# A change to a kernel

A Trainium2 kernel in Tile for eight cores. Each change is traced through the code before it is run; then its result is given, and at the end why.

## The inputs

From the reference program:

~~~python
kernel_name = 'mk_adaln_d1_jaxref_r8_597daf'
~~~

The reference program's inputs, by name, type and shape, before any split over the cores:

~~~text
L0_attn_x: bfloat16 [4, 512, 128]
L0_attn_emb_weight: bfloat16 [32, 16]
L0_attn_qkv_w: bfloat16 [3072, 128]
L0_attn_o_w: bfloat16 [128, 1024]
L0_ffn_router_w: bfloat16 [160, 128]
L0_ffn_expert_bias: bfloat16 [160]
L0_ffn_w_gate: bfloat16 [160, 64, 128]
L0_ffn_w_down: bfloat16 [160, 128, 64]
L0_ffn_w_gate_shared: bfloat16 [64, 128]
L0_ffn_w_down_shared: bfloat16 [128, 64]
L0_c: bfloat16 [4, 128]
L0_wmod: bfloat16 [128, 768]
~~~

## The kernel

This version passes the check below.

~~~python
import numpy as np
import ml_dtypes
from concourse import mybir
import concourse.bass as bass
BF = mybir.dt.bfloat16
F32 = mybir.dt.float32
I32 = mybir.dt.int32
AF = mybir.ActivationFunctionType
OP = mybir.AluOpType
AX = mybir.AxisListType
OKSUM = 128 * 32 + 16 * 512
LOWS = [0, 1, 2, 3, 4, 5, 6, 7, 8, 12, 16, 23, 32, 46, 64, 91]
def input_shard_spec():
    return {
        "L0_attn_x": (("core_a", "core_b"), None, None),
        "L0_c": (("core_a", "core_b"), None),
    }
def _bucket(rel):
    a = abs(rel)
    b = max(k for k in range(16) if LOWS[k] <= a)
    return b + (16 if rel > 0 else 0)
def _bias_select():
    d = np.zeros((2, 32, 512), np.float32)
    for half, s in ((0, 1), (1, -1)):
        far = 31 if s > 0 else 15
        for n in range(511):
            d[half, _bucket(s * (255 - n)), n] += 1.0
            d[half, far, n] -= 1.0
    return d
def kernel(tc, ins, outs):
    nc = tc.nc
    bf16 = ml_dtypes.bfloat16
    eye = np.eye(128, dtype=np.float32)
    c_sel = nc.inline_tensor(_bias_select().astype(bf16), name="c_sel")
    c_perm = nc.inline_tensor(np.stack([np.concatenate([eye[::-1], eye], 1), np.concatenate([eye, eye[::-1]], 1)]).astype(bf16), name="c_perm")
    c_eye = nc.inline_tensor(eye.astype(bf16), name="c_eye")
    c_selx = nc.inline_tensor(np.repeat(eye[0:32, 0:32], 64, axis=1).astype(bf16), name="c_selx")
    c_eye32 = nc.inline_tensor(eye, name="c_eye32")
    x = ins["L0_attn_x"]
    cv = ins["L0_c"]
    wmod = ins["L0_wmod"]
    qkv = ins["L0_attn_qkv_w"]
    o_w = ins["L0_attn_o_w"]
    emb = ins["L0_attn_emb_weight"]
    rw = ins["L0_ffn_router_w"]
    eb = ins["L0_ffn_expert_bias"]
    wg = ins["L0_ffn_w_gate"].rearrange("e i h -> (e i) h")
    wd = ins["L0_ffn_w_down"]
    wgs = ins["L0_ffn_w_gate_shared"]
    wds = ins["L0_ffn_w_down_shared"]
    b_dram = nc.dram_tensor("b_scr", [16, 512], F32)
    e_dram = nc.dram_tensor("e_scr", [16, 512], BF)
    c_dram = [nc.dram_tensor(f"c_scr{t}", [160, 128], BF) for t in range(2)]
    from contextlib import ExitStack
    ET = mybir.EngineType
    with ExitStack() as st:
        cst = st.enter_context(tc.sbuf_pool(name="cst", bufs=1))
        wrk = st.enter_context(tc.sbuf_pool(name="wrk", bufs=3))
        prg = st.enter_context(tc.sbuf_pool(name="prg", bufs=6))
        srg = st.enter_context(tc.sbuf_pool(name="srg", bufs=20))
        big = st.enter_context(tc.psum_pool(name="big", bufs=2))
        st.enter_context(tc.manual_schedule(engines={ET.PE, ET.Activation, ET.DVE, ET.Pool, ET.SP}))
        st_a = ExitStack()
        epl = st_a.enter_context(tc.sbuf_pool(name="epl", bufs=1))
        pp = st.enter_context(tc.psum_pool(name="pp", bufs=1))
        wup = cst.tile([128, 512], BF, name="wup")
        nc.vector.memset(wup[:], 0.0)
        pe_half = nc.tensor.snap(nc.tensor.partition_id() % 2)
        xt = cst.tile([128, 4, 128], BF, name="xt")
        nc.sync.dma_start(out=xt[:], in_=x[0].rearrange("(a p) d -> p a d", p=128))
        cT = cst.tile([128, 1], BF, name="cT")
        nc.scalar.dma_start(out=cT[:], in_=cv.rearrange("o d -> d o"))
        nc.scalar.preload_act_table_set("natural_log_exp_and_others")
        sel = cst.tile([32, 2, 512], BF, name="sel")
        nc.gpsimd.dma_start(out=sel[:], in_=c_sel.rearrange("o p f -> p o f"))
        em = cst.tile([32, 16], BF, name="em")
        nc.gpsimd.dma_start(out=em[:], in_=emb[:, :])
        p_half = nc.gpsimd.snap(nc.gpsimd.partition_id() % 2)
        perm = cst.tile([128, 256], BF, name="perm")
        nc.gpsimd.dma_start(out=perm[:], in_=c_perm[bass.ds(p_half, 1), :, :].rearrange("o p f -> p (o f)"))
        wm = cst.tile([128, 768], BF, name="wm")
        nc.sync.dma_start(out=wm[:], in_=wmod[:, :])
        wq = cst.tile([128, 3072], BF, name="wq")
        for j in range(3):
            nc.sync.dma_start_transpose(out=wq[:, 1024 * j:1024 * j + 1024].unsqueeze(1), in_=qkv[1024 * j:1024 * j + 1024, :])
        wgT = cst.tile([128, 10240], BF, name="wgT")
        wdD = cst.tile([128, 20480], BF, name="wdD")
        owT = cst.tile([128, 8, 128], BF, name="owT")
        rwT = cst.tile([128, 160], BF, name="rwT")
        wgsT = cst.tile([128, 64], BF, name="wgsT")
        xres = cst.tile([128, 2, 128], BF, name="xres")
        def fuse_wd(eng, k):
            o = 1 if k >= 8 else 0
            blk = wdD[64:128, 2048 * k:2048 * k + 2048].rearrange("p (k r) -> p k r", r=256)
            eng.tensor_copy(blk[:, :, o:o + 128], blk[:, :, o + 127:o + 255])
        def wd_ap(p):
            c = 256 * p + (1 if p >= 64 else 0)
            return wdD[:, c:c + 128]
        def warm(pool, tag, n):
            wps = pool.tile([128, 512], F32, name="wps", tag=tag)
            for _ in range(n):
                nc.tensor.matmul(wps[:], lhsT=wup[:, 0:128], rhs=wup[:], start=True, stop=True)
        one_k = cst.tile([1, 128], BF, name="one_k")
        one_c = cst.tile([128, 1], F32, name="one_c")
        madd = cst.tile([128, 4], F32, name="madd")
        V = cst.tile([128, 4, 16, 65], BF, name="V")
        nc.vector.memset(one_k[:], 1.0)
        eps = cst.tile([128, 1], F32, name="eps")
        nc.vector.memset(eps[:], 1e-5)
        nhalf = cst.tile([128, 4], F32, name="nhalf")
        nc.vector.memset(nhalf[:], -0.5)
        nc.vector.memset(one_c[:], 1.0)
        nc.vector.memset(madd[:], 0.0)
        nc.vector.memset(madd[:, 1::2], 1.0)
        nc.vector.memset(V[:, :, :, 64:65], 1.0)
        cex = cst.tile([128, 1], F32, name="cex")
        crec = cst.tile([128, 1], F32, name="crec")
        sc32 = cst.tile([128, 1], F32, name="sc32")
        schl = cst.tile([128, 2], BF, name="schl")
        schl_b = cst.tile([128, 2, 128], BF, name="schl_b")
        modg = cst.tile([128, 2, 128], F32, name="modg")
        gsgn = cst.tile([128, 2, 128], F32, name="gsgn")
        gate = cst.tile([128, 2, 128], F32, name="gate")
        modc = cst.tile([128, 4], F32, name="modc")
        st1 = cst.tile([128, 4, 6], F32, name="st1")
        mv1 = cst.tile([128, 4, 2], F32, name="mv1")
        rs1 = cst.tile([128, 4], F32, name="rs1")
        xn = cst.tile([128, 4, 128], BF, name="xn")
        hT = cst.tile([128, 512], BF, name="hT")
        hTq = cst.tile([128, 256], BF, name="hTq")
        warm(big, "big", 3)
        e_ps = pp.tile([16, 512], F32, name="e_ps", tag="a")
        nc.tensor.matmul(e_ps[:], lhsT=em[:], rhs=sel[:, bass.ds(pe_half, 1), :].rearrange("p o f -> p (o f)"), start=True, stop=True)
        warm(big, "big", 1)
        e_sb = cst.tile([16, 512], BF, name="e_sb")
        nc.scalar.activation(cex[:], cT[:], AF.Exp, scale=-1.0)
        for a in range(4):
            nc.vector.bn_stats(st1[:, a, :], xt[:, a, :])
        for a in range(4):
            nc.vector.bn_aggr(mv1[:, a, :], st1[:, a, :])
        nc.vector.tensor_scalar(cex[:], cex[:], 1.0, None, OP.add)
        nc.vector.reciprocal(crec[:], cex[:])
        nc.vector.tensor_mul(sc32[:], cT[:], crec[:])
        nc.vector.tensor_copy(schl[:, 0:1], sc32[:])
        nc.vector.tensor_sub(schl[:, 1:2], sc32[:], schl[:, 0:1])
        nc.scalar.activation(rs1[:], mv1[:, :, 1], AF.Ln, bias=eps[:])
        nc.scalar.activation(rs1[:], rs1[:], AF.Exp, scale=-0.5)
        nc.scalar.activation(e_sb[:], e_ps[:], AF.Exp)
        nc.gpsimd.dma_start(out=e_dram[:, :], in_=e_sb[:])
        nc.gpsimd.tensor_scalar(schl_b[:], schl[:].unsqueeze(2).to_broadcast([128, 2, 128]), 2.0, None, OP.mult)
        modc_ps = pp.tile([128, 4], F32, name="modc_ps", tag="k")
        for n, j in enumerate((0, 1, 3, 4)):
            for z in range(2):
                nc.tensor.matmul(modc_ps[:, n:n + 1], lhsT=wm[:, 128 * j:128 * j + 128], rhs=schl[:, z:z + 1], start=(z == 0), stop=(z == 1))
        warm(big, "big", 1)
        wps = big.tile([128, 512], F32, name="wps", tag="big")
        nc.tensor.matmul(wps[:, 0:256], lhsT=wup[:, 0:128], rhs=wup[:, 0:256], start=True, stop=True)
        nmr = cst.tile([128, 1], F32, name="nmr")
        nc.vector.tensor_scalar(nmr[:], mv1[:, 3, 0:1], rs1[:, 3:4], -1.0, OP.mult, OP.mult)
        for a in range(3):
            nc.vector.tensor_scalar(xn[:, a, :], xt[:, a, :], mv1[:, a, 0:1], rs1[:, a:a + 1], OP.subtract, OP.mult)
        nc.scalar.activation(xn[:, 3, :], xt[:, 3, :], AF.Identity, scale=rs1[:, 3:4], bias=nmr[:])
        nc.vector.tensor_add(modc[:], modc_ps[:], madd[:])
        hq_ps = pp.tile([128, 256], F32, name="hq_ps", tag="q")
        h_ps = [pp.tile([128, 256], F32, name=f"h_ps{z}", tag="va"[z]) for z in range(2)]
        for a in range(4):
            xa = xn[:, bass.ds(pe_half * (3 - 2 * a) + a, 1), :].rearrange("p o d -> p (o d)")
            if a < 2:
                nc.tensor.matmul(hq_ps[:, 128 * a:128 * a + 128], lhsT=xa, rhs=perm[:, 128:256], start=True, stop=True)
            nc.tensor.matmul(h_ps[a // 2][:, 128 * (a % 2):128 * (a % 2) + 128], lhsT=xa, rhs=perm[:, 0:128], start=True, stop=True)
        warm(big, "big", 1)
        nc.scalar.activation(hTq[:], hq_ps[:], AF.Identity, scale=modc[:, 1:2], bias=modc[:, 0:1])
        for z in range(2):
            nc.vector.tensor_scalar(hT[:, 256 * z:256 * z + 256], h_ps[z][:], modc[:, 1:2], modc[:, 0:1], OP.mult, OP.add)
        idn = cst.tile([128, 128], BF, name="idn")
        nc.sync.dma_start(out=idn[:], in_=c_eye[:, :])
        idn32 = cst.tile([128, 128], F32, name="idn32")
        nc.sync.dma_start(out=idn32[:], in_=c_eye32[:, :])
        ebias = cst.tile([1, 160], BF, name="ebias")
        nc.sync.dma_start(out=ebias[:], in_=eb[:].unsqueeze(0))
        wds_n = cst.tile([128, 64], BF, name="wds_n")
        nc.sync.dma_start(out=wds_n[:], in_=wds[:, :])
        selx = cst.tile([32, 32, 64], BF, name="selx")
        nc.sync.dma_start(out=selx[:].rearrange("p e i -> p (e i)"), in_=c_selx[:, :])
        E = epl.tile([128, 16, 384], BF, name="E")
        base = e_dram[:, :]
        for g in range(4):
            src = bass.AP(base.tensor, 4 * g * 512, [[1, 128], [512, 4], [1, 384]])
            nc.sync.dma_start(out=E[:, 4 * g:4 * g + 4, :], in_=src)
        nc.sync.dma_start_transpose(out=owT[:], in_=o_w[:, :])
        s_half = nc.sync.snap(nc.sync.partition_id() % 2)
        nc.sync.dma_start_transpose(out=rwT[:].unsqueeze(1), in_=rw[:, :])
        nc.sync.dma_start_transpose(out=wgsT[:].unsqueeze(1), in_=wgs[:, :])
        for t in range(2):
            nc.sync.dma_start(out=xres[:, t, :], in_=x[0, bass.ds(s_half * (384 - 256 * t) + 128 * t, 128), :])
        nc.sync.dma_start_transpose(out=wgT[:].unsqueeze(1), in_=wg[:, :])
        wd_flat = wd[:, :, :]
        def load_wd(c, n):
            nc.sync.dma_start_transpose(
                out=wdD[:, c:c + n].unsqueeze(1),
                in_=bass.AP(wd_flat.tensor, 64 * (c - (c == 16384)), [[64, n], [1, 128]]))
        load_wd(0, 8192)
        load_wd(8192, 5120)
        load_wd(13312, 3072)
        QT = cst.tile([128, 8, 256], BF, name="QT")
        KT = cst.tile([128, 8, 512], BF, name="KT")
        aT = cst.tile([128, 8, 2, 128], BF, name="aT")
        rec = cst.tile([128, 8, 2, 2, 1], F32, name="rec")
        Pt, Av, As, Tp, Sp = {}, {}, {}, {}, {}
        ORD = [(1, 0, 2, 3), (2, 1, 0, 3)]
        def evac(eng, out, in_):
            if eng is nc.scalar:
                nc.scalar.activation(out, in_, AF.Copy)
            else:
                eng.tensor_copy(out, in_)
        def proj_q(p, eng=nc.vector):
            q_ps = pp.tile([128, 256], F32, name="q_ps", tag="v" if p == 1 else "q")
            nc.tensor.matmul(q_ps[:], lhsT=wq[:, 128 * p:128 * p + 128], rhs=hTq[:], start=True, stop=True)
            evac(eng, QT[:, p, :], q_ps[:])
        def proj_k(p):
            k_ps = pp.tile([128, 512], F32, name="k_ps", tag="k")
            nc.tensor.matmul(k_ps[:], lhsT=wq[:, 1024 + 128 * p:1024 + 128 * p + 128], rhs=hT[:], start=True, stop=True)
            nc.vector.tensor_copy(KT[:, p, :], k_ps[:])
        def proj_v(a, g, eng, tag="v"):
            v_ps = pp.tile([128, 8, 64], F32, name="v_ps", tag=tag)
            nc.tensor.matmul(v_ps[:], lhsT=hT[:, 128 * a:128 * a + 128], rhs=wq[:, 2048 + 512 * g:2048 + 512 * g + 512], start=True, stop=True)
            pend.append((eng, V[:, a, 8 * g:8 * g + 8, 0:64], v_ps[:]))
        pend = []
        def evac_v():
            while pend:
                evac(*pend.pop(0))
        def scores(i, slots=range(4)):
            t, p = divmod(i, 8)
            if i not in Sp:
                Sp[i] = big.tile([128, 2, 4, 128], F32, name="s_ps", tag="big")
                Pt[i] = prg.tile([128, 2, 4, 128], BF, name="P", tag="p2")
            for s_ in slots:
                ka = ORD[t][s_]
                for h in range(2):
                    nc.tensor.matmul(
                        Sp[i][:, h, s_, :],
                        lhsT=KT[64 * h:64 * h + 64, p, 128 * ka:128 * ka + 128],
                        rhs=QT[64 * h:64 * h + 64, p, 128 * t:128 * t + 128], start=True, stop=True)
        def expo(i, a=0, b=4):
            nc.scalar.activation(Pt[i][:, :, a:b, :], Sp[i][:, :, a:b, :], AF.Exp, scale=0.125)
        def emul(i):
            t, p = divmod(i, 8)
            P = Pt[i]
            Eb = E[:, 2 * p:2 * p + 2, :].rearrange("p h (s q) -> p h s q", q=128)
            if i < 5:
                nc.gpsimd.tensor_mul(P[:, :, 0:2, :], P[:, :, 0:2, :], Eb[:, :, 0:2, :])
            elif t == 0:
                nc.gpsimd.tensor_mul(P[:, :, 0, :], P[:, :, 0, :], Eb[:, :, 0, :])
            else:
                nc.gpsimd.tensor_mul(P[:, :, 0, :], P[:, :, 0, :], Eb[:, :, 0, :])
        def emul_v(i):
            t, p = divmod(i, 8)
            P = Pt[i]
            Eb = E[:, 2 * p:2 * p + 2, :].rearrange("p h (s q) -> p h s q", q=128)
            b = 3 if t else 2
            nc.vector.tensor_mul(P[:, :, 1:b, :], P[:, :, 1:b, :], Eb[:, :, 1:b, :])
        def av_mm(i):
            t, p = divmod(i, 8)
            P = Pt[i]
            avb = pp.tile([128, 512], F32, name="av", tag="v" if i >= 8 and i % 2 else "a")
            av = avb[:, 0:130].rearrange("p (h d) -> p h d", h=2)
            Av[i] = av
            if i >= 5:
                nc.tensor.matmul(avb[:, 256:512], lhsT=wup[:, 0:128], rhs=wup[:, 0:256], start=True, stop=True)
            for h in range(2):
                for n, s_ in enumerate((3, 2, 1, 0)):
                    nc.tensor.matmul(av[:, h, :], lhsT=P[:, h, s_, :], rhs=V[:, ORD[t][s_], 2 * p + h, :], start=(n == 0), stop=(n == 3))
        def norm(i):
            t, p = divmod(i, 8)
            av = Av[i]
            nc.vector.reciprocal(rec[:, p, t], av[:, :, 64:65])
            As[i] = wrk.tile([128, 2, 64], BF, name="a_sb")
            nc.vector.tensor_mul(As[i][:], av[:, :, 0:64], rec[:, p, t].to_broadcast([128, 2, 64]))
        def transp_mm(i, a_sb):
            t_ps = pp.tile([128, 128], F32, name="t_ps", tag="q")
            nc.tensor.matmul(t_ps[:], lhsT=a_sb[:].rearrange("p h d -> p (h d)"), rhs=perm[:, 128:256], start=True, stop=True)
            Tp[i] = t_ps
        def transp_evac(i, eng):
            t, p = divmod(i, 8)
            evac(eng, aT[:, p, t, :], Tp[i][:])
        rga = cst.tile([128, 128], F32, name="rga")
        xdg = cst.tile([128, 2, 128], F32, name="xdg")
        rw32 = cst.tile([128, 160], F32, name="rw32")
        wdsT = cst.tile([64, 128], BF, name="wdsT")
        cntE = cst.tile([16, 1], F32, name="cntE")
        ejk = cst.tile([16, 512], BF, name="ejk")
        lok = cst.tile([128, 32], F32, name="lok")
        cnt = cst.tile([128, 1], F32, name="cnt")
        okf = cst.tile([1, 1], I32, name="okf")
        att, xps, lgp, cbp, acc, Su, Ct = {}, {}, {}, {}, {}, {}, {}
        def gates():
            modg_ps = pp.tile([128, 2, 128], F32, name="modg_ps", tag="a")
            for n, j in enumerate((2, 5)):
                for z in range(2):
                    nc.tensor.matmul(modg_ps[:, n, :], lhsT=schl_b[:, z, :], rhs=wm[:, 128 * j:128 * j + 128], start=(z == 0), stop=(z == 1))
            nc.scalar.activation(modg[:], modg_ps[:], AF.Copy)
        def gate_ops(k, z):
            if z == 0:
                nc.gpsimd.tensor_scalar(gsgn[:, k, :], modg[:, k, :], 0.0, -0.5, OP.is_ge, OP.add)
            if z == 1:
                nc.gpsimd.tensor_mul(gate[:, k, :], modg[:, k, :], gsgn[:, k, :])
            if z == 2:
                nc.gpsimd.tensor_scalar(gate[:, k, :], gate[:, k, :], 0.25, 2.0, OP.max, OP.mult)
            if z == 3:
                nc.gpsimd.tensor_mul(gate[:, k, :], gate[:, k, :], gsgn[:, k, :])
        def aside(i):
            if i in (1, 2, 3):
                gate_ops(0, i - 1)
            if i == 6:
                nc.scalar.activation(rga[:], gate[:, 0, :], AF.Ln, scale=0.25)
                nc.scalar.activation(rga[:], rga[:], AF.Exp, scale=-1.0)
            if i == 7:
                gate_ops(0, 3)
            if i == 8:
                nc.gpsimd.tensor_mul(rga[:], rga[:], gsgn[:, 0, :])
            if i == 9:
                nc.gpsimd.tensor_mul(xdg[:], xres[:], rga[:].unsqueeze(1).to_broadcast([128, 2, 128]))
            if i == 10:
                nc.gpsimd.tensor_copy(rw32[:], rwT[:])
            if i == 8:
                ds_ps = pp.tile([64, 128], BF, name="ds_ps", tag="k")
                nc.tensor.transpose(ds_ps[:], wds_n[:], idn[:])
                nc.vector.tensor_copy(wdsT[:], ds_ps[:])
        x1 = cst.tile([128, 2, 128], F32, name="x1")
        st2 = cst.tile([128, 2, 6], F32, name="st2")
        mv2 = cst.tile([128, 2, 2], F32, name="mv2")
        rs2 = cst.tile([128, 2], F32, name="rs2")
        xn2 = cst.tile([128, 2, 128], F32, name="xn2")
        hhi = cst.tile([128, 2, 128], BF, name="hhi")
        hfu = cst.tile([128, 2, 128], F32, name="hfu")
        prb = cst.tile([128, 2, 160], F32, name="prb")
        prz = cst.tile([128, 2, 160], F32, name="prz")
        msk = prz
        mx8 = cst.tile([128, 2, 8], F32, name="mx8")
        sm = cst.tile([128, 2], F32, name="sm")
        rsm = cst.tile([128, 2], F32, name="rsm")
        cmb = cst.tile([128, 2, 160], BF, name="cmb")
        cbT = cst.tile([128, 2, 128], BF, name="cbT")
        cb0 = cst.tile([32, 2, 128], BF, name="cb0")
        ssh = cst.tile([64, 2, 128], BF, name="ssh")
        xsh = cst.tile([128, 2, 128], F32, name="xsh")
        yt = hfu
        NS = 16
        def ptile(shape, dt, name):
            return pp.tile(shape, dt, name=name, tag="k")
        def oproj(t, ps):
            if t not in att:
                att[t] = pp.tile([128, 128], F32, name=f"att{t}", tag="ka"[t])
            for p in ps:
                nc.tensor.matmul(att[t][:], lhsT=aT[:, p, t, :], rhs=owT[:, p, :], start=(p == 0), stop=False)
            if 7 in ps:
                nc.tensor.matmul(att[t][:], lhsT=idn32[:], rhs=xdg[:, t, :], start=False, stop=True)
        def x1_stage(t):
            nc.vector.tensor_mul(x1[:, t, :], att[t][:], gate[:, 0, :])
            nc.vector.bn_stats(st2[:, t, :], x1[:, t, :])
            nc.vector.bn_aggr(mv2[:, t, :], st2[:, t, :])
        def rstd(t, eng):
            r = rs2[:, t:t + 1]
            if eng is nc.scalar:
                nc.scalar.activation(r, mv2[:, t, 1:2], AF.Ln, bias=eps[:])
                nc.scalar.activation(r, r, AF.Exp, scale=-0.5)
            else:
                nc.gpsimd.tensor_scalar(r, mv2[:, t, 1:2], 1e-5, None, OP.add)
                nc.gpsimd.tensor_tensor(r, r, nhalf[:, 0:1], OP.pow)
        def xn_stage(t):
            nc.vector.tensor_scalar(xn2[:, t, :], x1[:, t, :], mv2[:, t, 0:1], rs2[:, t:t + 1], OP.subtract, OP.mult)
        def x2_mm(t):
            xps[t] = ptile([128, 128], F32, f"x2_ps{t}")
            nc.tensor.transpose(xps[t][:], xn2[:, t, :], idn32[:])
        def x2_evac(t):
            nc.vector.tensor_scalar(hfu[:, t, :], xps[t][:], modc[:, 3:4], modc[:, 2:3], OP.mult, OP.add)
            nc.vector.tensor_copy(hhi[:, t, :], hfu[:, t, :])
        def lg_mm(t):
            lgp[t] = ptile([128, 160], F32, f"lg_ps{t}")
            nc.tensor.matmul(lgp[t][:], lhsT=one_k[:], rhs=ebias[:], start=True, stop=False)
            nc.tensor.matmul(lgp[t][:], lhsT=hfu[:, t, :], rhs=rw32[:], start=False, stop=True)
        def lg_post(t):
            nc.vector.max(mx8[:, t, :], lgp[t][:])
            nc.vector.match_replace(prz[:, t, :], mx8[:, t, :], lgp[t][:], -3.0e38)
        def mask(t):
            nc.vector.tensor_scalar(msk[:, t, :], prz[:, t, :], -2.9e38, None, OP.is_le)
        def probs(t):
            nc.scalar.activation(prb[:, t, :], lgp[t][:], AF.Tanh, scale=0.5)
        def cmb_vec(t):
            nc.vector.scalar_tensor_tensor(cmb[:, t, :], prb[:, t, :], 1.0, msk[:, t, :], OP.add, OP.mult, accum_out=sm[:, t:t + 1])
        def cmb_mm(t):
            cbp[t] = ptile([128, 2, 128], BF, f"cb_ps{t}")
            nc.tensor.transpose(cbp[t][:, 0, :], cmb[:, t, 2 * NS:160], idn[:])
            nc.tensor.transpose(cbp[t][0:32, 1, :], cmb[:, t, 0:2 * NS], idn[:])
        def cb_evac(t, eng=nc.gpsimd):
            nc.vector.tensor_copy(cbT[:, t, :], cbp[t][:, 0, :])
            eng.dma_start(out=bass.AP(c_dram[t][:, :].tensor, 0, [[128, 64], [8192, 2], [1, 128]]), in_=cbT[:, t, :])
            nc.vector.tensor_copy(cb0[:, t, :], cbp[t][0:32, 1, :])
            if t == 1:
                nc.gpsimd.dma_start(out=bass.AP(c_dram[t][:, :].tensor, 128 * 128, [[128, 16], [2048, 2], [1, 128]]), in_=cb0[:, t, :])
        def fetch(t, c):
            C = crg.tile([128, 16, 128], BF, name="C", tag="c4")
            Ct[t, c] = C
            for par in range(2):
                off = par * 8192 + (c - 1) * 2048 if c else 16384 + par * 2048
                src = bass.AP(c_dram[t][:, :].tensor, off, [[0, 64], [128, 16], [1, 128]])
                nc.sync.dma_start(out=C[64 * par:64 * par + 64, :, :], in_=src)
        Ups = {}
        def silu(t, g):
            nc.scalar.activation(Su[t, g][:], Ups[t, g][:], AF.Silu)
        def up(t, g, act=True):
            Su[t, g] = srg.tile([128, 8, 128], BF, name="S", tag="s2")
            u_ps = big.tile([128, 8, 128], F32, name="u_ps", tag="big")
            Ups[t, g] = u_ps
            for j in range(8):
                p = 8 * g + j
                nc.tensor.matmul(u_ps[:, j, :], lhsT=wgT[:, 128 * p:128 * p + 128], rhs=hhi[:, t, :], start=True, stop=True)
            if act:
                silu(t, g)
        csp = {}
        def pick(t, g):
            for z in range(2):
                cs_ps = pp.tile([128, 4, 128], F32, name="cs_ps", tag="qv"[z])
                csp[t, g, z] = cs_ps
                for j in range(4):
                    p = 8 * g + 4 * z + j
                    nc.tensor.matmul(cs_ps[:, j, :], lhsT=selx[:, 2 * p:2 * p + 2, :], rhs=cb0[:, t, :], start=True, stop=True)
        def weigh(t, g, zs=range(2)):
            S = Su[t, g]
            if t == 0 and 8 * g < NS:
                if (t, g, 0) not in csp:
                    pick(t, g)
                for z in zs:
                    cs_ps = csp[t, g, z]
                    nc.vector.tensor_mul(S[:, 4 * z:4 * z + 4, :], S[:, 4 * z:4 * z + 4, :], cs_ps[:])
            else:
                o = 8 * (g % 2)
                nc.vector.tensor_mul(S[:], S[:], Ct[t, g // 2][:, o:o + 8, :])
        def down(t, g):
            if g == 0:
                acc[t] = pp.tile([128, 128], F32, name=f"acc{t}", tag="ak"[t])
            for j in range(8):
                p = 8 * g + j
                nc.tensor.matmul(acc[t][:], lhsT=Su[t, g][:, j, :], rhs=wd_ap(p), start=(p == 0), stop=(p == 79))
        sps = {}
        def shared_up():
            sh_ps = ptile([64, 2, 128], F32, "sh_ps")
            nc.tensor.matmul(sh_ps[:], lhsT=wgsT[:], rhs=hhi[:], start=True, stop=True)
            nc.scalar.activation(ssh[:], sh_ps[:], AF.Silu)
        def shared_down():
            sps[0] = ptile([128, 2, 128], F32, "os_ps")
            for t in range(2):
                nc.tensor.matmul(sps[0][:, t, :], lhsT=ssh[:, t, :], rhs=wdsT[:], start=True, stop=True)
        def shared_add():
            nc.vector.tensor_mul(xsh[:], sps[0][:], gate[:, 1:2, :].to_broadcast([128, 2, 128]))
            nc.gpsimd.tensor_add(xsh[:], xsh[:], x1[:])
            nc.vector.tensor_scalar(rsm[:], sm[:], 2e-9, 0.4, OP.add, OP.mult)
            nc.vector.reciprocal(rsm[:], rsm[:])
        def finish(t):
            nc.vector.scalar_tensor_tensor(yt[:, t, :], acc[t][:], rsm[:, t:t + 1], gate[:, 1, :], OP.mult, OP.mult)
            nc.vector.tensor_add(yn[:, t, :], yt[:, t, :], xsh[:, t, :])
        def interleave(yout):
            for par in range(2):
                z_ps = pp.tile([128, 128], F32, name="z_ps", tag="qv"[par])
                for t in range(2):
                    nc.tensor.matmul(z_ps[64 * t:64 * t + 64, :], lhsT=idn[:, par::2], rhs=yn[:, t, :], start=True, stop=True)
                evac((nc.vector, nc.scalar)[par], yout[:, par, :], z_ps[:])
        def range_check(k):
            if k == 0:
                nc.vector.tensor_scalar(ejk[:], e_sb[:], 1e-10, None, OP.is_ge)
                nc.vector.scalar_tensor_tensor(ejk[:], e_sb[:], 1e10, ejk[:], OP.is_le, OP.mult, accum_out=cntE[:])
                recf = rec[:].rearrange("p a b c o -> p (a b c o)")
                nc.vector.tensor_scalar(lok[:], recf, 1e-30, None, OP.is_ge)
                nc.vector.scalar_tensor_tensor(lok[:], recf, 1e20, lok[:], OP.is_le, OP.mult, accum_out=cnt[:])
            else:
                ok_ps = ptile([1, 1], F32, "ok_ps")
                nc.tensor.matmul(ok_ps[:], lhsT=cnt[:], rhs=one_c[:], start=True, stop=False)
                nc.tensor.matmul(ok_ps[:], lhsT=cntE[:], rhs=one_c[0:16, :], start=False, stop=True)
                nc.vector.tensor_copy(okf[:], ok_ps[:])
        proj_q(0, nc.scalar)
        for z in range(2):
            k_ps = pp.tile([128, 256], F32, name="k_ps", tag="ka"[z])
            nc.tensor.matmul(k_ps[:], lhsT=wq[:, 1024:1152], rhs=hT[:, 256 * z:256 * z + 256], start=True, stop=True)
            nc.vector.tensor_copy(KT[:, 0, 256 * z:256 * z + 256], k_ps[:])
        proj_q(1)
        scores(0)
        expo(0)
        proj_k(1)
        proj_v(0, 0, nc.scalar, "a")
        proj_v(1, 0, nc.scalar)
        evac_v()
        emul(0)
        for i in range(16):
            if i > 0:
                expo(i)
            evac_v()
            if 4 <= i:
                transp_evac(i - 4, nc.vector)
            if i + 1 < 16:
                scores(i + 1)
            if i < 6:
                proj_k(i + 2)
                proj_q(i + 2)
            if i >= 6:
                emul_v(i - 1)
            if i == 14:
                lg_mm(0)
            if i == 11:
                oproj(0, range(8))
                x1_stage(0)
            if i == 0:
                gates()
            if i >= 2:
                av_mm(i - 2)
                if i == 13:
                    x2_mm(0)
                    x2_evac(0)
                if i == 14:
                    lg_post(0)
                    mask(0)
                if i == 15:
                    up(0, 0, False)
                norm(i - 2)
            if i >= 3:
                transp_mm(i - 3, As[i - 3])
            if i < 6:
                proj_v((2, 3, 0, 1, 2, 3)[i], (0, 0, 1, 1, 1, 1)[i], nc.vector if i == 0 else nc.scalar)
            if i > 0:
                emul(i)
            aside(i)
            if i == 12:
                rstd(0, nc.scalar)
                xn_stage(0)
        A, B = 0, 1
        nc.scalar.preload_act_table_set("silu_and_others")
        probs(0)
        silu(A, 0)
        up(A, 1)
        cmb_vec(0)
        transp_evac(12, nc.vector)
        av_mm(14)
        emul_v(15)
        norm(14)
        cmb_mm(0)
        transp_mm(13, As[13])
        for z in range(4):
            gate_ops(1, z)
        cb_evac(0)
        transp_evac(13, nc.vector)
        up(A, 2)
        av_mm(15)
        norm(15)
        transp_mm(14, As[14])
        transp_evac(14, nc.vector)
        fuse_wd(nc.gpsimd, 0)
        up(A, 3)
        transp_mm(15, As[15])
        transp_evac(15, nc.vector)
        oproj(1, range(7))
        range_check(0)
        up(A, 4)
        oproj(1, [7])
        x1_stage(1)
        st_a.close()
        crg = st.enter_context(tc.sbuf_pool(name="crg", bufs=6, reuse_waits="tile"))
        y = cst.tile([128, 2, 128], BF, name="y")
        yn = cst.tile([128, 2, 128], BF, name="yn")
        y2 = cst.tile([128, 2, 128], BF, name="y2")
        rstd(1, nc.gpsimd)
        for k in range(1, 5):
            fuse_wd(nc.gpsimd, k)
        for c in range(1, 5):
            fetch(A, c)
        up(A, 5)
        weigh(A, 0, [0])
        range_check(1)
        xn_stage(1)
        weigh(A, 0, [1])
        up(A, 6)
        up(A, 7)
        x2_mm(1)
        x2_evac(1)
        down(A, 0)
        lg_mm(1)
        probs(1)
        lg_post(1)
        up(A, 8)
        mask(1)
        cmb_vec(1)
        up(A, 9)
        pick(A, 1)
        cmb_mm(1)
        cb_evac(1, nc.sync)
        for k in range(5, 8):
            fuse_wd(nc.gpsimd, k)
        load_wd(16384, 4096)
        for c in range(5):
            fetch(B, c)
        for k in range(8, 10):
            fuse_wd(nc.gpsimd, k)
        ops = {"u": up, "w": weigh, "d": down, "p": pick}
        seq = ("wA1 uB0 s0 wA2 wA3 uB1 dA1 s1 dA2 wA4 uB2 dA3 s2 wA5 uB3 dA4 wA6 uB4 dA5 wA7 uB5 dA6 uB6 dA7 wA8 uB7 wA9 uB8 dA8 wB0 uB9 dB0 wB1 dA9 dB1 "
               "wB2 wB3 dB2 wB4 dB3 wB5 dB4 wB6 dB5 wB7 dB6 wB8 dB7 wB9 dB8 f0 dB9 f1")
        for w in seq.split():
            if w[0] in ops:
                ops[w[0]]("AB".index(w[1]), int(w[2]))
            elif w[0] == "s":
                (shared_up, shared_down, shared_add)[int(w[1])]()
            else:
                finish(int(w[1]))
        interleave(y)
        okv = nc.values_load(okf[0:1, 0:1], min_val=0, max_val=16384)
        with tc.If(okv < OKSUM):
            eb_ps = ptile([16, 512], F32, "eb_ps")
            nc.tensor.matmul(eb_ps[:], lhsT=em[:], rhs=sel[:, bass.ds(pe_half, 1), :].rearrange("p o f -> p (o f)"), start=True, stop=True)
            eb_sb = prg.tile([16, 512], F32, name="eb_sb", tag="p2")
            nc.vector.tensor_copy(eb_sb[:, 0:512], eb_ps[:])
            nc.sync.dma_start(out=b_dram[:, :], in_=eb_sb[:, 0:512])
            bbase = b_dram[:, :]
            for p in range(8):
                a_sb = [wrk.tile([128, 2, 64], BF, name="a_sb") for _ in range(2)]
                for h in range(2):
                    B = prg.tile([128, 512], F32, name="B", tag="p2")
                    nc.sync.dma_start(out=B[:, 0:384], in_=bass.AP(bbase.tensor, (2 * p + h) * 512, [[1, 128], [1, 384]]))
                    for qt in range(2):
                        f_ps = pp.tile([128, 512], F32, name="f_ps", tag="v")
                        nc.tensor.matmul(f_ps[:], lhsT=QT[64 * h:64 * h + 64, p, 128 * qt:128 * qt + 128], rhs=KT[64 * h:64 * h + 64, p, :], start=True, stop=True)
                        sf = prg.tile([128, 512], F32, name="sf", tag="p2")
                        nc.vector.tensor_scalar(sf[:, 0:512], f_ps[:], 0.125, None, OP.mult)
                        for a in range(2 + qt):
                            o = 128 * (1 - a + qt)
                            nc.vector.tensor_add(sf[:, 128 * a:128 * a + 128], sf[:, 128 * a:128 * a + 128], B[:, o:o + 128])
                        mxr = wrk.tile([128, 1], F32, name="mxr")
                        nc.vector.reduce_max(mxr[:], sf[:, 0:512], axis=AX.X)
                        nc.vector.tensor_scalar(mxr[:], mxr[:], -1.0, None, OP.mult)
                        lsum = wrk.tile([128, 1], F32, name="lsum")
                        pf = prg.tile([128, 1024], BF, name="pf", tag="p2")
                        nc.scalar.activation(pf[:, 0:512], sf[:, 0:512], AF.Exp, bias=mxr[:], accum_out=lsum[:])
                        nc.vector.reciprocal(lsum[:], lsum[:])
                        tp_ps = ptile([128, 512], BF, "tp_ps")
                        for a in range(4):
                            nc.tensor.transpose(tp_ps[:, 128 * a:128 * a + 128], pf[:, 128 * a:128 * a + 128], idn[:])
                        nc.vector.tensor_copy(pf[:, 512:1024], tp_ps[:])
                        fo_ps = pp.tile([128, 64], F32, name="fo_ps", tag="a")
                        for a in range(4):
                            nc.tensor.matmul(fo_ps[:], lhsT=pf[:, 512 + 128 * a:640 + 128 * a], rhs=V[:, a, 2 * p + h, 0:64], start=(a == 0), stop=(a == 3))
                        nc.vector.tensor_scalar(a_sb[qt][:, h, :], fo_ps[:], lsum[:], None, OP.mult)
                for qt in range(2):
                    transp_mm(8 * qt + p, a_sb[qt])
                    transp_evac(8 * qt + p, nc.vector)
            att.clear()
            for t in range(2):
                oproj(t, range(8))
                x1_stage(t)
                rstd(t, nc.gpsimd)
                xn_stage(t)
                x2_mm(t)
                x2_evac(t)
                lg_mm(t)
                lg_post(t)
                mask(t)
                probs(t)
                cmb_vec(t)
                cmb_mm(t)
                cb_evac(t)
            shared_up()
            shared_down()
            shared_add()
            for t in range(2):
                for g in range(10):
                    if g % 2 == 0 and (t == 1 or 8 * g >= NS):
                        fetch(t, g // 2)
                    csp.clear()
                    up(t, g)
                    weigh(t, g)
                    down(t, g)
            for t in range(2):
                finish(t)
            interleave(y2)
            nc.gpsimd.tensor_copy(y[:], y2[:])
        every = cst.tile([128, 8, 256], BF, name="every")
        half = [every[64 * t:64 * t + 64] for t in range(2)]
        with tc.collective(replica_groups=[list(range(8))], shared_outs=[every[:]], sems=2) as cc:
            for t in range(2):
                cc.remote_dma_broadcast_einops(half[t], y[64 * t:64 * t + 64].rearrange("p t d -> p (t d)"), remote_sem=cc.sems[t], repeat="R p f -> S p R f")
            for t in range(2):
                cc.wait_inc(cc.sems[t], 16, acquire=[half[t]])
        for t in range(2):
            for k, eng in enumerate((nc.sync, nc.scalar)):
                dst = bass.AP(outs[0][:, :, :].tensor, 128 * (128 * t + k * (384 - 256 * t)), [[256, 64], [512 * 128, 4], [1, 256]])
                eng.dma_start(out=dst, in_=every[64 * t:64 * t + 64, k::2, :])
~~~

## The check

Each version is built for the chip and then run in the instruction-level simulator with its race detector on. The run must end, and the outputs must be finite and agree with the reference within bounds. A version can fail by a data race, a semaphore race, a deadlock, NaN or inf, wrong values, a read of memory that it has not written, or a refusal by the build. The simulator fills memory that was never written with NaN and refuses most reads of bytes that still belong to an earlier tile. Tile gives a tile its slot at its first write; tiles of one tag take their slots in the order in which the code first writes them, while other ready work may be reordered; a deadlock over slots is found when the kernel is built.

## Change 1, to the kernel above

~~~diff
--- before.py
+++ after.py
@@ -498,9 +498,9 @@
                 transp_evac(i - 4, nc.vector)
             if i + 1 < 16:
                 scores(i + 1)
-            if i < 6:
-                proj_k(i + 2)
-                proj_q(i + 2)
+            if i == 0:
+                proj_k(2)
+                proj_q(2)
             if i >= 6:
                 emul_v(i - 1)
             if i == 14:
@@ -525,6 +525,9 @@
                 transp_mm(i - 3, As[i - 3])
             if i < 6:
                 proj_v((2, 3, 0, 1, 2, 3)[i], (0, 0, 1, 1, 1, 1)[i], nc.vector if i == 0 else nc.scalar)
+            if i < 5:
+                proj_k(i + 3)
+                proj_q(i + 3)
             if i > 0:
                 emul(i)
             aside(i)
~~~

### Trace

1. Hunks.
   - Hunk 1 replaces `if i < 6: proj_k(i + 2); proj_q(i + 2)` by `if i == 0: proj_k(2); proj_q(2)`, placed after `scores(i + 1)`. It touches PSUM tags "k" and "q" of `pp`, and `KT`, `QT`.
   - Hunk 2 adds `if i < 5: proj_k(i + 3); proj_q(i + 3)` after the `proj_v` line and before `emul(i)`. It touches the same tags and tensors. No shape, semaphore or pool size is altered.

2. Coverage of `KT` and `QT`. The prologue gives p = 0 and 1. Trip 0 gives 2 (hunk 1) and 3 (hunk 2); trips 1, 2, 3, 4 give 4, 5, 6, 7. So every p from 0 to 7 is written once. Readers: `scores(i + 1)` at trip 1 reads p = 2, written at trip 0; at trip 2 it reads 3, also from trip 0; at trip 6 it reads 7, from trip 4. Each write precedes its read, and no p is missing.

3. Tag "k" (one slot, `bufs=1`). `proj_k` writes `k_ps` by a matmul and copies it out with `nc.vector.tensor_copy(KT[:, p, :], k_ps[:])` in the next line. Trip 0 now holds two such pairs, each complete before the next. The next other user of "k" in the loop is `ds_ps` in `aside(8)`. The tag alternates write and read with nothing left open.

4. Tags "a" and "v" near the new place. `proj_v` leaves `v_ps` (tag "v") unread until `evac_v()` of the next trip. The moved calls have p = 3 to 7, so `"v" if p == 1 else "q"` selects "q", never "v". The open `v_ps` is not in their way.

5. Tag "q" (one slot): is another tile open at the new place? Its users in the loop are `q_ps` in `proj_q` and `t_ps` in `transp_mm`.
   - `transp_mm(i - 3, As[i - 3])` runs for `i >= 3` and writes `t_ps`. The only read of it is `evac(eng, aT[:, p, t, :], Tp[i][:])` in `transp_evac`, called as `if 4 <= i: transp_evac(i - 4, nc.vector)`, at the head of the following trip.
   - Before the change, trip 4 ran `transp_evac(0)`, then `proj_q(6)` with its copy, then `transp_mm(1)`. The slot was empty each time.

6. Trips after the change, on "q".
   - Trip 0: `proj_q(2)` write and copy, then `proj_q(3)` write and copy.
   - Trips 1 and 2: `proj_q(4)` and `proj_q(5)`; no `transp_mm` yet, since `i >= 3` is false.
   - Trip 3: `transp_mm(0)` writes `t_ps`; then `proj_q(6)` asks for the same single slot while `t_ps` still has its read to come, at trip 4.
   - Trip 4 would repeat this with `transp_mm(1)` and `proj_q(7)`; trip 5 and later add no projection.

7. Who waits on whom at trip 3? The matmul of `proj_q(6)` is the first write of `q_ps`, so it needs the slot of `t_ps`(0), which is released only after all of that tile's accessors, `transp_evac(0)` included. `transp_evac(0, nc.vector)` is a DVE copy. `proj_q(6)` uses the default `eng=nc.vector`, so its copy into `QT[:, 6, :]` is also on DVE, and the code writes it before `transp_evac(0)`. That copy waits for the matmul on PE. The cycle is: PE matmul of `q_ps`(6) → DVE `transp_evac(0)` → (DVE order) DVE copy of `QT` 6 → the same PE matmul.

8. Could reordering break the cycle? `transp_evac(0)` is ready as soon as `transp_mm(0)` completes, so a free DVE order would let it go first. But `tc.manual_schedule(engines={ET.PE, ET.Activation, ET.DVE, ET.Pool, ET.SP})` names both PE and DVE, so their instructions keep the written order. The Trainium skill page on PSUM gives the vector queue as strict FIFO, so nothing at run time overtakes either. A second buffer does not exist: `pp` has `bufs=1`, and no other tag is offered to `q_ps` for p = 6.

9. Remaining places. `emul(i)` and `aside(i)` follow the new lines and work on `Pt`, `E` and gate tensors, not on "q". SBUF and PSUM sizes are unchanged. The matmul and copy operands are the same as before.

10. Weighing. Data coverage, tags "k" and "v", and operand rules close. The one fault is the circular wait over the single "q" slot at trip 3, from the written order alone and independent of timing. The forecast is a deadlock over slots, found when the kernel is built, before any value is computed. The residual doubt is whether the manual schedule leaves DVE any freedom to hoist `transp_evac(0)`.

Verdict before the run: it deadlocks (chance of passing: 4 in 100).

### Result

The version deadlocked.

~~~text
concourse.bass_interp.DeadlockException: Deadlock detected!
Tile q_ps_442 (needed by I-443, InstMatmult from kernel.py::218) is waiting for a slot of tag 'q' of pool 'pp' (bufs=1); all of that tag's slots are held by t_ps_435.
If the tiles on a line above must be live at the same time, raise bufs= for their tag or give some of them another tag.
Core 0, ins I-444, InstTensorCopy from kernel.py::215 deadlocked waiting for instruction I-443, InstMatmult from kernel.py::218 to complete in instruction I-444
Core 0, ins I-449, InstTensorCopy from kernel.py::215 deadlocked waiting for instruction I-444, InstTensorCopy from kernel.py::215 to start in instruction I-449
Core 0, ins I-452, InstMatmult from kernel.py::240 deadlocked waiting for instruction I-443, InstMatmult from kernel.py::218 to start in instruction I-452
Core 0, ins I-453, InstMatmult from kernel.py::240 deadlocked waiting for instruction I-452, InstMatmult from kernel.py::240 to start in instruction I-453
Core 0, ins I-454, InstMatmult from kernel.py::240 deadlocked waiting for instruction I-453, InstMatmult from kernel.py::240 to start in instruction I-454
Core 0, ins I-456, InstMatmult from kernel.py::240 deadlocked waiting for instruction I-453, InstMatmult from concourse/kernel
~~~

## Why change 1 failed

Another version passed the same check. Against the failing version:

~~~diff
--- before.py
+++ after.py
@@ -521,13 +521,13 @@
                 if i == 15:
                     up(0, 0, False)
                 norm(i - 2)
+            if i < 5:
+                proj_k(i + 3)
+                proj_q(i + 3)
             if i >= 3:
                 transp_mm(i - 3, As[i - 3])
             if i < 6:
                 proj_v((2, 3, 0, 1, 2, 3)[i], (0, 0, 1, 1, 1, 1)[i], nc.vector if i == 0 else nc.scalar)
-            if i < 5:
-                proj_k(i + 3)
-                proj_q(i + 3)
             if i > 0:
                 emul(i)
             aside(i)
~~~

Pool `pp` has `bufs=1`, so tag "q" has one slot, shared by `q_ps` and `t_ps`. A tile's slot is freed only when all of its accessors are done, its last reader included.

At trip 3 the failing version first runs `transp_mm(i - 3, As[i - 3])`, which writes `t_ps` for i = 0. It then runs `proj_q(i + 3)`, that is `proj_q(6)`. The only reader of that `t_ps` is `transp_evac(i - 4, nc.vector)`, at the head of trip 4.

The message says `q_ps_442`, needed by matmul I-443, waits while `t_ps_435` holds the slot. I-444 (the `QT` copy, since it is an `evac` copy that waits for that matmul) waits for I-443. I-449, the next copy from the same line of `evac` and so `transp_evac(0)` (the `evac_v()` of trip 4 copies on the scalar engine), comes later on the vector engine and waits for I-444 to start. The reader that would free the slot is thus queued behind the copy that needs the slot: a cycle. The PE matmuls listed after it, such as I-452, queue behind I-443.

The repair puts `proj_k(i + 3)` and `proj_q(i + 3)` before `transp_mm`. At trip 3 `q_ps` is written and copied out before `t_ps` takes the slot, and at trip 4 `transp_evac(0)` has already run when `proj_q(7)` asks. That removes the cycle rather than silencing the check.

The rule comes from the code and the message: with one slot and a fixed order on each engine, a tile's last reader must not be written behind an instruction of its engine that waits for the next tile's first write.

On a chip. The build stops while the instructions are being ordered, so no program exists and nothing reaches a chip.

The trace in hindsight. Steps 5 to 7 decided it: the single "q" slot, held from `transp_mm(0)` in trip 3 to `transp_evac(0)` in trip 4, with `proj_q(6)` between them. Recounted against the code, the values of p per trip, the tag users and the reads by `scores` agree. The doubt left in step 10, whether the manual schedule lets the vector engine hoist `transp_evac(0)`, is settled: the message has I-449 waiting for I-444 to start. Step 8 inferred that fixed order from `manual_schedule` and the strict FIFO queue; the message bears it out. The trace named no second fault.

To carry over. When a call is moved past another user of the same tag in a `bufs=1` pool under a manual schedule, find where the open tile's last reader is written: if it comes after the next tile's first write on an engine that must first run that tile's copy, the order deadlocks.
